# A change to a kernel

A Trainium2 kernel in raw Bass. Each change is traced through the code before it is run; then its result is given, and at the end why.

## The reference

~~~python
import numpy as np
import jax
import jax.numpy as jnp
def _softmax(x, axis=-1):
    return jax.nn.softmax(x, axis=axis)
def _gelu(x):
    return jax.nn.gelu(x, approximate=True)
def _silu(x):
    return jax.nn.silu(x)
def _sigmoid(x):
    return jax.nn.sigmoid(x)
def _layernorm(x, axis=-1, eps=1e-05):
    m = jnp.mean(x, axis=axis, keepdims=True)
    v = jnp.var(x, axis=axis, keepdims=True)
    return (x - m) / jnp.sqrt(v + eps)
def _scatter_add(tgt, idx, src, axis=0):
    return tgt.at[idx].add(src)
def _segment_sum(src, seg, n):
    return jax.ops.segment_sum(src, seg, n)
kernel_name = 'mk_gnn_resnorm_d2_gnn_r8_18dec5'
def setup_inputs(seed: int=0):
    np.random.seed(seed)
    _w = jnp.asarray
    def _rec_inputs():
        import jax
        import jax.numpy as jnp
        _gk = jax.random.key(seed)
        x = 0.0001712 + 1 * jax.random.normal(jax.random.fold_in(_gk, 1), (12500, 16), jnp.float32)
        src = jax.random.randint(jax.random.fold_in(_gk, 2), (400000,), 0, 12500, jnp.int32)
        dst = jax.random.randint(jax.random.fold_in(_gk, 3), (400000,), 0, 12500, jnp.int32)
        _o = jnp.argsort(dst, stable=True)
        src = src[_o]
        dst = dst[_o]
        edge_attr_16 = 2.32446e-05 + 1 * jax.random.normal(jax.random.fold_in(_gk, 12), (400000, 16), jnp.float32)
        edge_type_8 = jax.random.randint(jax.random.fold_in(_gk, 13), (400000,), 0, 8, jnp.int32)
        return (x, src, dst, edge_attr_16, edge_type_8)
    x, src, dst, edge_attr_16, edge_type_8 = _rec_inputs()
    def _L0_gnn_setup():
        import jax, jax.numpy as jnp
        import numpy as np
        N_NODES = 6250
        N_EDGES = 62500
        IN_F = 16
        OUT_F = 16
        E_DIM = 16
        key = jax.random.key(seed)
        k1, k2, k3, k4, k5 = jax.random.split(key, 5)
        feat = jax.random.normal(k1, (N_NODES, IN_F), dtype=jnp.float32)
        efeat = jax.random.normal(k2, (N_EDGES, E_DIM), dtype=jnp.float32)
        W_e = jax.random.normal(k3, (E_DIM, IN_F * OUT_F), dtype=jnp.float32) * (1.0 / np.sqrt(E_DIM))
        b_e = jnp.zeros((IN_F * OUT_F,), dtype=jnp.float32)
        bias = jnp.zeros((OUT_F,), dtype=jnp.float32)
        src = jax.random.randint(k4, (N_EDGES,), 0, N_NODES, dtype=jnp.int32)
        dst = jax.random.randint(k5, (N_EDGES,), 0, N_NODES, dtype=jnp.int32)
        return {'feat': feat, 'efeat': efeat, 'W_e': W_e, 'b_e': b_e, 'bias': bias, 'src': src, 'dst': dst}
    _L0_gnn_all = _L0_gnn_setup()
    _L0_gnn_in = {k: v for k, v in _L0_gnn_all.items() if k in ('W_e', 'b_e', 'bias')}
    del _L0_gnn_all
    def _L1_gnn_setup():
        import jax, jax.numpy as jnp
        import numpy as np
        N_NODES = 12500
        N_EDGES = 125000
        MSG_DIM = 16
        HID_DIM = 16
        N_EDGE_TYPE = 8
        key = jax.random.key(seed)
        ks = jax.random.split(key, 9)
        features = jax.random.normal(ks[0], (N_NODES, HID_DIM), dtype=jnp.float32)
        edge_src = jax.random.randint(ks[1], (N_EDGES,), 0, N_NODES, dtype=jnp.int32)
        edge_dst = jax.random.randint(ks[2], (N_EDGES,), 0, N_NODES, dtype=jnp.int32)
        edge_type = jax.random.randint(ks[3], (N_EDGES,), 0, N_EDGE_TYPE, dtype=jnp.int32)
        edge_emb = jax.random.normal(ks[4], (N_EDGE_TYPE, MSG_DIM * HID_DIM), dtype=jnp.float32) * 0.1
        s = 1.0 / np.sqrt(HID_DIM)
        w_ih = jax.random.uniform(ks[5], (3 * HID_DIM, MSG_DIM), minval=-s, maxval=s, dtype=jnp.float32)
        w_hh = jax.random.uniform(ks[6], (3 * HID_DIM, HID_DIM), minval=-s, maxval=s, dtype=jnp.float32)
        b_ih = jax.random.uniform(ks[7], (3 * HID_DIM,), minval=-s, maxval=s, dtype=jnp.float32)
        b_hh = jax.random.uniform(ks[8], (3 * HID_DIM,), minval=-s, maxval=s, dtype=jnp.float32)
        return {'features': features, 'edge_src': edge_src, 'edge_dst': edge_dst, 'edge_type': edge_type, 'edge_emb': edge_emb, 'w_ih': w_ih, 'w_hh': w_hh, 'b_ih': b_ih, 'b_hh': b_hh}
    _L1_gnn_all = _L1_gnn_setup()
    _L1_gnn_in = {k: v for k, v in _L1_gnn_all.items() if k in ('edge_emb', 'w_ih', 'w_hh', 'b_ih', 'b_hh')}
    del _L1_gnn_all
    return {'x': x, 'src': src, 'dst': dst, 'edge_attr_16': edge_attr_16, 'edge_type_8': edge_type_8, 'L0_gnn_W_e': _L0_gnn_in['W_e'], 'L0_gnn_b_e': _L0_gnn_in['b_e'], 'L0_gnn_bias': _L0_gnn_in['bias'], 'L1_gnn_edge_emb': _L1_gnn_in['edge_emb'], 'L1_gnn_w_ih': _L1_gnn_in['w_ih'], 'L1_gnn_w_hh': _L1_gnn_in['w_hh'], 'L1_gnn_b_ih': _L1_gnn_in['b_ih'], 'L1_gnn_b_hh': _L1_gnn_in['b_hh']}
def reference(x, src, dst, edge_attr_16, edge_type_8, L0_gnn_W_e, L0_gnn_b_e, L0_gnn_bias, L1_gnn_edge_emb, L1_gnn_w_ih, L1_gnn_w_hh, L1_gnn_b_ih, L1_gnn_b_hh):
    import jax
    import jax.numpy as jnp
    def _L0_gnn_ref(feat, efeat, W_e, b_e, bias, src, dst):
        import jax, jax.numpy as jnp
        import numpy as np
        N_NODES = 6250
        N_EDGES = 62500
        IN_F = 16
        OUT_F = 16
        E_DIM = 16
        E = efeat.shape[0]
        N, in_f = feat.shape
        out_f = bias.shape[0]
        ew = (efeat @ W_e + b_e).reshape(E, in_f, out_f)
        msg = jnp.einsum('ei,eio->eo', feat[src], ew)
        summed = jax.ops.segment_sum(msg, dst, num_segments=N)
        cnt = jax.ops.segment_sum(jnp.ones((E,), feat.dtype), dst, num_segments=N)
        neigh = summed / jnp.maximum(cnt, 1.0)[:, None]
        return neigh + bias
    def _L1_gnn_ref(features, edge_src, edge_dst, edge_type, edge_emb, w_ih, w_hh, b_ih, b_hh):
        import jax, jax.numpy as jnp
        import numpy as np
        N_NODES = 12500
        N_EDGES = 125000
        MSG_DIM = 16
        HID_DIM = 16
        N_EDGE_TYPE = 8
        n_nodes = features.shape[0]
        A = edge_emb[edge_type].reshape(-1, MSG_DIM, HID_DIM)
        h_src = features[edge_src]
        msg = jnp.einsum('emh,eh->em', A, h_src)
        m = jax.ops.segment_sum(msg, edge_dst, num_segments=n_nodes)
        gi = m @ w_ih.T + b_ih
        gh = features @ w_hh.T + b_hh
        i_r, i_z, i_n = jnp.split(gi, 3, axis=-1)
        h_r, h_z, h_n = jnp.split(gh, 3, axis=-1)
        r = jax.nn.sigmoid(i_r + h_r)
        z = jax.nn.sigmoid(i_z + h_z)
        n = jnp.tanh(i_n + r * h_n)
        h_new = (1.0 - z) * n + z * features
        return h_new
    x = _layernorm(x + _L0_gnn_ref(x, edge_attr_16, L0_gnn_W_e, L0_gnn_b_e, L0_gnn_bias, src, dst), axis=-1)
    x = _layernorm(x + _L1_gnn_ref(x, src, dst, edge_type_8, L1_gnn_edge_emb, L1_gnn_w_ih, L1_gnn_w_hh, L1_gnn_b_ih, L1_gnn_b_hh), axis=-1)
    return x
_drawn_inputs = setup_inputs
def setup_inputs(seed=0):
    import zlib
    import numpy as np
    out = dict(_drawn_inputs(seed))
    spreads = {'L0_gnn_b_e': (0.0, 0.1), 'L0_gnn_bias': (0.0, 0.1)}
    factors = {}
    for name, (base, spread) in spreads.items():
        noise = np.random.default_rng([zlib.crc32(name.encode()), seed]).standard_normal(out[name].shape)
        drawn = base * np.exp(spread * noise) if base else spread * noise
        out[name] = jnp.asarray(drawn.astype(out[name].dtype))
    for name, factor in factors.items():
        out[name] = (out[name] * factor).astype(out[name].dtype)
    return out
~~~

## The kernel

This version passes the check below. Lines that stand in the diff are not repeated here, as marked.

~~~python
import concourse.bass as bass
from concourse import mybir
P = 128
F = 16
K2 = F * F
ALU = mybir.AluOpType
# ... lines 7 to 18 stand in the diff
    NB = E // BLK
    assert NB * BLK == E and NB % 2 == 1 and NB <= P and T * F == P
    R = 125
    C = N // R
    assert R * C == N
    ZW = K2 + 1 + F
# ... lines 25 to 30 stand in the diff
    h_dram = nc.dram_tensor("h_rows", [N, F], F32, kind="Internal").ap()
    span_dram = nc.dram_tensor("block_span", [NB, 2], I32, kind="Internal").ap()
    from contextlib import ExitStack
    with ExitStack() as ctx:
        def sb(name, shape, dt=F32):
            return ctx.enter_context(nc.sbuf_tensor(name, shape, dt))[tuple(slice(None) for _ in shape)]
        def ps(name, shape):
            return ctx.enter_context(nc.psum_tensor(name, shape, F32))[tuple(slice(None) for _ in shape)]
# ... lines 39 to 46 stand in the diff
        eab = [sb(f"eab{b}", [P, G, F]) for b in range(2)]
# ... lines 48 to 54 stand in the diff
        ones_row = sb("ones_row", [1, NB])
        win_f = sb("win_f", [1, NB])
        win_sum = sb("win_sum", [1, NB + 1])
        win_first = sb("win_first", [1, NB + 1], I32)
        lo_i = sb("lo_i", [P, NB, 2], I32)
        lo_f = sb("lo_f", [P, NB])
        col_i = sb("col_i", [P, P], I32)
        col_f = sb("col_f", [P, P])
        ident = sb("ident", [P, P])
        sumS = sb("sumS", [P, ZW])
        sumT = sb("sumT", [P, 3, P])
        W0 = sb("W0", [P, 3, F + 1])
        A1 = sb("A1", [P, ROWS1])
        gate_w = sb("gate_w", [ROWS1, GC])
# ... lines 69 to 77 stand in the diff
        psT = ps("psT", [P, PB])
        psR = ps("psR", [P, PB])
        psN = ps("psN", [P, 5, PB])
        s_w = sem("s_w")
        s_w0z = sem("s_w0z")
        s_const = sem("s_const")
        s_colf = sem("s_colf")
        s_dr = sem("s_dr")
        s_v = sem("s_v")
        s_span = sem("s_span")
        s_var = sem("s_var")
        s_spd = sem("s_spd")
        s_spr = sem("s_spr")
        s_meta = sem("s_meta")
        s_init = sem("s_init")
        s_agg = [sem(f"s_agg{k}") for k in range(2)]
        s_nt = sem("s_nt")
        s_nv = sem("s_nv")
        s_a = sem("s_a")
        s_h = sem("s_h")
        s_hd = sem("s_hd")
        s_ht = sem("s_ht")
        s_hc = sem("s_hc")
        s_g = sem("s_g")
# ... lines 102 to 162 stand in the diff
            sp.dma_start(A1[:, AGG1:ROWS1], A_t).then_inc(s_w, 16)
            sp.dma_start(gate_w[0:F, 0:2 * F], w_hhT[:, 0:2 * F]).then_inc(s_w, 16)
            sp.dma_start(gate_w[0:F, 3 * F:GC], w_hhT[:, 2 * F:3 * F]).then_inc(s_w, 16)
            sp.dma_start(gate_w[F:F + 1, 0:3 * F], b_ih).then_inc(s_w, 16)
            sp.dma_start(gate_w[F + 1:F + 2, 0:2 * F], b_hh[:, 0:2 * F]).then_inc(s_w, 16)
            sp.dma_start(gate_w[F + 1:F + 2, 3 * F:GC], b_hh[:, 2 * F:3 * F]).then_inc(s_w, 16)
            sp.dma_start(gate_w[AGG1:ROWS1, 0:3 * F], w_ihT).then_inc(s_w, 16)
            sp.dma_start(bias_b[:], bias[0, :].partition_broadcast(R)).then_inc(s_w, 16)
            sp.dma_start(xn[:], x.rearrange("(r c) f -> r c f", c=C)).then_inc(s_w, 16)
# ... lines 172 to 196 stand in the diff
                            ).then_inc(l["got"][buf][j], 16)
                for_each_block(pool, body)
            pool.iota(col_i[:], [[1, P]], base=0, channel_multiplier=0).then_inc(s_const, 1)
            pool.memset(ident[:], 0.0).then_inc(s_const, 1)
# ... lines 201 to 206 stand in the diff
        @block.scalar
# ... lines 208 to 232 stand in the diff
            act.activation(st[2][:], st[1][:], ACT.Sqrt, bias=eps[:, 0:1], scale=1.0 / F).then_inc(s_a, 1)
            for g in range(C // 4):
                act.wait_ge(s_ht, g + 1)
                v = nodeT[0:2 * F, 0:N].rearrange("f (r c) -> f c r", c=C)[:, 4 * g:4 * g + 4, :]
                act.copy(v, psN[0:2 * F, g % 5, 0:4 * R].rearrange("f (c r) -> f c r", r=R)).then_inc(s_hc, 1)
            evacuate(1)
            for g in range(n_gate):
                c0, c1 = 8 * g, min(8 * g + 8, C)
                act.wait_ge(s_g, g + 1)
                act.activation(rz[:, c0:c1, :],
                               psN[0:R, g % 5, 0:GC * (c1 - c0)].rearrange("r (c k) -> r c k", k=GC)[:, :, 0:2 * F],
                               ACT.Sigmoid).then_inc(s_sig, 1)
                act.wait_ge(s_gn, 2 * g + 2)
                act.activation(ya[:, c0:c1, :], ya[:, c0:c1, :], ACT.Tanh).then_inc(s_a, 1)
            act.wait_ge(s_var, 2)
            act.activation(st[2][:], st[1][:], ACT.Sqrt, bias=eps[:, 0:1], scale=1.0 / F).then_inc(s_a, 1)
        @block.tensor
        def _(pe):
# ... lines 251 to 281 stand in the diff
            sums(0)
            pe.wait_ge(s_agg[0], 1)
            for g in range(5):
                for c in range(20 * g, 20 * g + 20):
                    t = pe.transpose(psN[0:R, g, (c - 20 * g) * (F + 1):(c - 20 * g + 1) * (F + 1)],
                                     cols(nodeT[0:F + 1, :], c), ident[0:F + 1, 0:F + 1])
                t.then_inc(s_nt, 1)
            pe.wait_ge(s_h, 1)
            for g in range(C // 4):
                if g >= 5:
                    pe.wait_ge(s_hc, g - 4)
                for c in range(4 * g, 4 * g + 4):
# ... lines 294 to 302 stand in the diff
                    pe.wait_ge(s_gn, 2 * (g - 4))
                for c in range(8 * g, min(8 * g + 8, C)):
                    t = pe.matmul(psN[0:R, g % 5, (c - 8 * g) * GC:(c - 8 * g + 1) * GC],
                                  cols(nodeT, c), gate_w[:], start=True, stop=True)
                t.then_inc(s_g, 1)
        @block.vector
        def _(dve):
            steps = [0]
            def step(ins):
                steps[0] += 1
                ins.then_inc(s_v, 1)
                dve.wait_ge(s_v, steps[0])
            def bc(t, n):
                return t.unsqueeze(2).to_broadcast([t.shape[0], t.shape[1], n])
# ... lines 317 to 332 stand in the diff
                        dve.tensor_tensor(typ_hot[:], col_f[:, 0:T].unsqueeze(1).to_broadcast([P, G, T]),
                                          bc(typ[buf], T), ALU.is_equal).then_inc(l["hot"], 1)
# ... lines 335 to 363 stand in the diff
                step(dve.tensor_tensor(yb[:], ya[:], bc(st[0], F), ALU.subtract))
# ... lines 365 to 406 stand in the diff
            for g in range(5):
                dve.wait_ge(s_nt, g + 1)
                v = psN[0:R, g, 0:20 * (F + 1)].rearrange("r (c f) -> r c f", f=F + 1)
                cs = slice(20 * g, 20 * g + 20)
                step(dve.tensor_scalar(st[0][:, cs], v[:, :, F], 1.0, None, ALU.max))
                step(dve.reciprocal(st[0][:, cs], st[0][:, cs]))
                step(dve.tensor_tensor(ya[:, cs, :], v[:, :, 0:F], bc(st[0][:, cs], F), ALU.mult))
            step(dve.tensor_tensor(ya[:], ya[:], xn[:], ALU.add))
            centre_and_square()
# ... lines 416 to 422 stand in the diff
                v = psN[0:R, g % 5, 0:GC * (c1 - c0)].rearrange("r (c k) -> r c k", k=GC)
                dve.wait_ge(s_sig, g + 1)
                dve.tensor_tensor(ya[:, c0:c1, :], rz[:, c0:c1, 0:F], v[:, :, 3 * F:GC], ALU.mult).then_inc(s_gn, 1)
                dve.wait_ge(s_gn, 2 * g + 1)
                dve.tensor_tensor(ya[:, c0:c1, :], ya[:, c0:c1, :], v[:, :, 2 * F:3 * F], ALU.add).then_inc(s_gn, 1)
            dve.wait_ge(s_a, 1 + n_gate)
            hv = h[:, :, 0:F]
            step(dve.tensor_tensor(yb[:], hv, ya[:], ALU.subtract))
            step(dve.tensor_tensor(yb[:], yb[:], rz[:, :, F:2 * F], ALU.mult))
            step(dve.tensor_tensor(ya[:], ya[:], hv, ALU.add))
            step(dve.tensor_tensor(ya[:], ya[:], yb[:], ALU.add))
            centre_and_square()
            dve.wait_ge(s_a, 2 + n_gate)
            step(dve.reciprocal(st[3][:], st[2][:]))
            dve.tensor_tensor(yb[:], yb[:], bc(st[3], F), ALU.mult).then_inc(s_out, 1)
_INS = ["x", "src", "dst", "edge_attr_16", "edge_type_8", "W_e", "b_e", "bias", "A_t", "w_ihT", "w_hhT", "b_ih", "b_hh"]
def kernel(x, src, dst, edge_attr_16, edge_type_8, L0_gnn_W_e, L0_gnn_b_e, L0_gnn_bias, L1_gnn_edge_emb,
           L1_gnn_w_ih, L1_gnn_w_hh, L1_gnn_b_ih, L1_gnn_b_hh):
    import numpy as np
    import concourse.bacc as bacc
    from concourse.bass_utils import run_bass_kernel_spmd
    n_types = L1_gnn_edge_emb.shape[0]
    given = dict(
        x=x, src=src, dst=dst, edge_attr_16=edge_attr_16, edge_type_8=edge_type_8,
        W_e=np.asarray(L0_gnn_W_e).reshape(K2, F), b_e=np.asarray(L0_gnn_b_e).reshape(F, F),
        bias=np.asarray(L0_gnn_bias).reshape(1, F),
        A_t=np.asarray(L1_gnn_edge_emb).reshape(n_types, F, F).transpose(0, 2, 1).reshape(n_types * F, F),
        w_ihT=np.asarray(L1_gnn_w_ih).T, w_hhT=np.asarray(L1_gnn_w_hh).T,
        b_ih=np.asarray(L1_gnn_b_ih).reshape(1, 3 * F), b_hh=np.asarray(L1_gnn_b_hh).reshape(1, 3 * F))
    nc = bacc.Bacc("TRN2", target_bir_lowering=False, num_devices=1)
    arrays, args = {}, []
    for name in _INS:
        a = np.ascontiguousarray(given[name])
        arrays[f"in_{name}"] = a
        args.append(nc.dram_tensor(f"in_{name}", a.shape, mybir.dt.from_np(a.dtype), kind="ExternalInput").ap())
    args.append(nc.dram_tensor("out_0", x.shape, F32, kind="ExternalOutput").ap())
    build(nc, *args)
    r = run_bass_kernel_spmd(nc, [arrays], core_ids=[0])
    return r.results[0]["out_0"]
~~~

## The check

Each version is built for the chip and then run in the instruction-level simulator with its race detector on. The run must end, and the outputs must be finite and agree with the reference within bounds. A version can fail by a data race, a semaphore race, a deadlock, NaN or inf, wrong values, a read of memory that it has not written, or a refusal by the build. The simulator fills memory that was never written with NaN and refuses most reads of bytes that still belong to an earlier tile. The race detector takes semaphore waits and drains, with what follows from them, as order. Queue order serves between TensorE's matmuls and transposes, except in the row-tile case below; on another engine it does not order a compute instruction's write after an earlier compute instruction's read, whatever the distance. It also counts as data races, when nothing orders them, two engines on one PSUM bank and 32-partition quadrant, reads included; two matmuls from different row tiles of one tiling mode into one bank and quadrant; and two Pool instructions in which different Q7 cores both read or both write the same 16 partitions, the cores being counted from each operand's start partition. A wait on an engine's compute instruction covers its earlier compute instructions. Most reads of SBUF or PSUM bytes last written under another tensor's name are refused, padding included.

## Change 1, to the kernel above

~~~diff
--- before.py
+++ after.py
@@ -7,12 +7,18 @@
 ACT = mybir.ActivationFunctionType
 AX = mybir.AxisListType
 F32 = mybir.dt.float32
+F32R = mybir.dt.float32r
 I32 = mybir.dt.int32
 G = 25
-CH = 5
-NCH = G // CH
+H_PE = (5, 7)
+NCH = 5
+TC = 8
+HALF = TC // 2
 BLK = P * G
 LOG_P = 7
+def chunk_cols(k):
+    gp = G - H_PE[k]
+    return [gp * j // (NCH - 1) for j in range(NCH)] + [G]
 def build(nc, x, src, dst, ea, etype, W_e, b_e, bias, A_t, w_ihT, w_hhT, b_ih, b_hh, out):
     N, E = x.shape[0], src.shape[0]
     T = A_t.shape[0] // F
@@ -25,6 +31,8 @@
     NPAD = N + P
     AGG1 = 32
     ROWS1 = AGG1 + F
+    NG = -(-N // (TC * P))
+    HM = max(H_PE)
     n_gate = -(-C // 8)
     GC = 4 * F
     PB = 512
@@ -39,8 +47,19 @@
         def sem(name):
             return ctx.enter_context(nc.semaphore(name))
         nodeT = sb("nodeT", [ROWS1, NPAD])
-        z = [sb(f"z{b}", [P, G, ZW]) for b in range(2)]
+        z_mem = [sb(f"z{b}", [P, G * ZW]) for b in range(2)]
+        z = [m.rearrange("p (g c) -> p g c", c=ZW) for m in z_mem]
         onehot = sb("onehot", [P, G, P])
+        srcb = [sb(f"srcb{b}", [P, HM * P], I32) for b in range(2)]
+        src_mod = sb("src_mod", [P, HM * P], I32)
+        pick = sb("pick", [P, HALF, HM * P], F32R)
+        chunk_node_i = sb("chunk_node_i", [P, TC], I32)
+        chunk_node = sb("chunk_node", [P, TC])
+        table = sb("table", [P, TC, NG, F])
+        table_p = [sb(f"table_{n}", [P, TC * NG * F], F32R) for n in ("hi", "lo")]
+        grp = sb("grp", [P, HM], I32)
+        grp_hot = sb("grp_hot", [P, HM, NG])
+        cand = sb("cand", [P, HM, NG, F])
         xs = [sb(f"xs{b}", [P, G, F]) for b in range(2)]
         idx = [sb(f"idx{b}", [P, G], I32) for b in range(2)]
         dstb = [sb(f"dstb{b}", [P, G], I32) for b in range(2)]
@@ -48,7 +67,7 @@
         typ = [sb(f"typ{b}", [P, G], I32) for b in range(2)]
         typ_hot = sb("typ_hot", [P, G, T])
         rel = sb("rel", [P, G])
-        dst_rows = sb("dst_rows", [NB, BLK], I32)
+        dst_rows = z_mem[0][0:NB, 0:BLK].bitcast(I32)
         span = sb("span", [NB, 2], I32)
         span_hi = sb("span_hi", [NB, 1], I32)
         span_row = sb("span_row", [1, NB, 2], I32)
@@ -69,9 +88,8 @@
         bias_b = sb("bias_b", [R, F])
         xn = sb("xn", [R, C, F])
         h = sb("h", [R, C, 2 * F])
-        ya = sb("ya", [R, C, F])
-        yb = sb("yb", [R, C, F])
-        rz = sb("rz", [R, C, 2 * F])
+        ya, yb = (z_mem[1][0:R, k * C * F:(k + 1) * C * F].rearrange("r (c f) -> r c f", f=F) for k in range(2))
+        rz = z_mem[1][0:R, 2 * C * F:4 * C * F].rearrange("r (c f) -> r c f", f=2 * F)
         st = [sb(f"st{k}", [R, C]) for k in range(4)]
         eps = sb("eps", [R, 1])
         psM = ps("psM", [P, PB])
@@ -102,61 +120,101 @@
         s_sig = sem("s_sig")
         s_gn = sem("s_gn")
         s_out = sem("s_out")
+        s_tab = [sem(f"s_tab{k}") for k in range(2)]
+        s_split = sem("s_split")
+        s_loads = sem("s_loads")
         s_turn = sem("s_turn")
         s_done = sem("s_done")
         L = []
         for k in range(2):
             L.append(dict(
                 inp=[sem(f"l{k}_in{b}") for b in range(2)],
-                got=[[sem(f"l{k}_got{b}_{j}") for j in range(NCH)] for b in range(2)],
+                srcb=[sem(f"l{k}_srcb{b}") for b in range(2)],
+                got=[[sem(f"l{k}_got{b}_{j}") for j in range(NCH - 1)] for b in range(2)],
+                picked=sem(f"l{k}_picked"), mod=sem(f"l{k}_mod"), pick=sem(f"l{k}_pick"), cand=sem(f"l{k}_cand"),
+                grp=sem(f"l{k}_grp"), hot_g=sem(f"l{k}_hot_g"), mask=sem(f"l{k}_mask"), sel=sem(f"l{k}_sel"),
                 z=sem(f"l{k}_z"), x=sem(f"l{k}_x"), hot=sem(f"l{k}_hot"), rel=sem(f"l{k}_rel"),
                 match=sem(f"l{k}_match"), mm=sem(f"l{k}_mm"), mS=sem(f"l{k}_mS"),
                 tp=sem(f"l{k}_tp"), tS=sem(f"l{k}_tS"), res=sem(f"l{k}_res"), acc=sem(f"l{k}_acc")))
         CREDIT = 2 * NCH
         def cols(t, c):
             return t[:, c:N:C]
-        def for_each_block(eng, body):
-            with eng.Fori(0, NB // 2) as i:
+        def for_each_block(eng, body, peeled=1):
+            n = (NB - peeled) // 2
+            with eng.Fori(0, n) as i:
                 for b in range(2):
                     body(2 * i + b, b, i)
-            body(NB - 1, 0, NB // 2)
+            for b in range(2 * n, NB):
+                body(b, b % 2, b // 2)
         def windows_of(eng, b):
             n_win = eng.value_load(span_row[0:1, bass.ds(b, 1), 1:2].rearrange("p a b -> p (a b)"),
                                    min_val=1, max_val=(N - 1) // P + 1)
             first = eng.value_load(win_first[0:1, bass.ds(b, 1)], min_val=0, max_val=NB * P)
             return first, n_win
+        def windows_in_all(eng):
+            return eng.value_load(win_first[0:1, NB:NB + 1], min_val=1, max_val=NB * P)
         def for_each_window(eng, first, n_win, body):
             with eng.Fori(0, n_win) as q:
                 body(first + q, q)
         block = ctx.enter_context(nc.Block())
         @block.sync
         def _(sp):
-            blk = lambda a, b: a[bass.ds(b * BLK, BLK)].rearrange("(p g) -> p g", g=G)
+            def split(k, b, a, t, s):
+                gp, e0 = G - H_PE[k], b * BLK
+                pat = "(p g) -> p g" if len(a.shape) == 1 else "(p g) f -> p g f"
+                sp.dma_start(t[:, 0:gp], a[bass.ds(e0, P * gp)].rearrange(pat, p=P)).then_inc(s, 16)
+                sp.dma_start(t[:, gp:G], a[bass.ds(e0 + P * gp, P * H_PE[k])].rearrange(pat, p=P)).then_inc(s, 16)
             def load(k, b, buf):
                 s = L[k]["inp"][buf]
-                sp.dma_start(idx[buf][:], blk(src, b)).then_inc(s, 16)
-                sp.dma_start(dstb[buf][:], blk(dst, b)).then_inc(s, 16)
-                if k == 0:
-                    sp.dma_start(eab[buf][:], ea[bass.ds(b * BLK, BLK), :].rearrange("(p g) f -> p g f", g=G)).then_inc(s, 16)
-                else:
-                    sp.dma_start(typ[buf][:], blk(etype, b)).then_inc(s, 16)
+                split(k, b, src, idx[buf], s)
+                split(k, b, dst, dstb[buf], s)
+                split(k, b, *((ea, eab[buf]) if k == 0 else (etype, typ[buf])), s)
+            def load_srcb(k, b, buf):
+                n = P * H_PE[k]
+                sp.dma_start(srcb[buf][:, 0:n], src[bass.ds(b * BLK + BLK - n, n)].partition_broadcast(P)).then_inc(
+                    L[k]["srcb"][buf], 16)
+            def first_loads(k):
+                load(k, 0, 0)
+                load_srcb(k, 0, 0)
+                load(k, 1, 1)
+                load_srcb(k, 1, 1)
+            def load_table(k, rows):
+                whole = N // (TC * P)
+                for c in range(TC):
+                    sp.dma_start(table[:, c, 0:whole, :],
+                                 rows[0:whole * TC * P, :].rearrange("(g c p) f -> p c g f", c=TC, p=P)[:, c]).then_inc(s_tab[k], 16)
+                n0, c = whole * TC * P, 0
+                while n0 < N:
+                    m = min(P, N - n0)
+                    sp.dma_start(table[0:m, c, whole, :], rows[n0:n0 + m, :]).then_inc(s_tab[k], 16)
+                    n0, c = n0 + m, c + 1
             def edge_loads(k):
-                used = L[k]["z"]
-                with sp.Fori(0, NB // 2 - 1) as i:
+                l = L[k]
+                sp.wait_ge(l["mod"], 1)
+                load_srcb(k, 2, 0)
+                def more(b, buf, with_srcb):
+                    sp.wait_ge(l["z"], CREDIT + NCH * (b + 1))
+                    sp.sem_inc(s_loads)
+                    load(k, b + 2, buf)
+                    if with_srcb:
+                        load_srcb(k, b + 3, 1 - buf)
+                with sp.Fori(0, (NB - 3) // 2) as i:
                     for buf in range(2):
-                        sp.wait_ge(used, CREDIT + NCH * (2 * i + buf + 1))
-                        load(k, 2 * i + buf + 2, buf)
-                sp.wait_ge(used, CREDIT + NCH * (NB - 2))
-                load(k, NB - 1, 0)
-            load(0, 0, 0)
-            load(0, 1, 1)
-            sp.dma_start(dst_rows[:], dst.rearrange("(b e) -> b e", e=BLK)).then_inc(s_dr, 16)
+                        more(2 * i + buf, buf, True)
+                more(NB - 3, 0, False)
+            first_loads(0)
+            rows = dst.rearrange("(b e) -> b e", e=BLK)
+            nb16 = NB // 16 * 16
+            sp.dma_start(dst_rows[0:nb16, :], rows[0:nb16, :]).then_inc(s_dr, 16)
+            sp.dma_start(dst_rows[nb16:NB, :], rows[nb16:NB, :]).then_inc(s_dr, 16)
+            sp.wait_ge(s_init, 1)
+            load_table(0, x)
             sp.wait_ge(s_span, 1)
             sp.dma_start(span_dram, span[:]).then_inc(s_spd, 16)
             sp.wait_ge(s_spd, 16)
             sp.dma_start(span_row[:], span_dram.rearrange("(a b) c -> a b c", a=1)).then_inc(s_spr, 16)
             sp.dma_start(lo_i[:], span_dram.partition_broadcast(P)).then_inc(s_spr, 16)
-            sp.wait_ge(s_w0z, 3)
+            sp.wait_ge(s_w0z, 1)
             sp.dma_start(W0[:, 0, 0:F], W_e[0:P, :]).then_inc(s_w, 16)
             sp.dma_start(W0[:, 1, 0:F], W_e[P:2 * P, :]).then_inc(s_w, 16)
             sp.dma_start(W0[1:1 + F, 2, 0:F], b_e).then_inc(s_w, 16)
@@ -172,25 +230,28 @@
             edge_loads(0)
             sp.wait_ge(s_h, 1)
             sp.dma_start(h_dram.rearrange("(r c) f -> r c f", c=C), h[:, :, 0:F]).then_inc(s_hd, 16)
-            load(1, 0, 0)
-            load(1, 1, 1)
+            first_loads(1)
+            sp.wait_ge(s_hd, 16)
+            load_table(1, h_dram)
             edge_loads(1)
             sp.wait_ge(s_out, 1)
             sp.dma_start(out.rearrange("(r c) f -> r c f", c=C), yb[:]).then_inc(s_done, 16)
             sp.wait_ge(s_done, 16)
+        N_TAB = 16 * (TC + -(-(N % (TC * P)) // P))
         N_W = 12 * 16
         @block.gpsimd
         def _(pool):
             def gathers(k, table):
                 l = L[k]
+                cut = chunk_cols(k)
                 def body(b, buf, r):
-                    pool.wait_ge(l["inp"][buf], 48 * (r + 1))
+                    pool.wait_ge(l["inp"][buf], 96 * (r + 1))
                     if k == 0:
                         pool.wait_ge(l["x"], b + 1)
-                    for j in range(NCH):
+                    for j in range(NCH - 1):
                         pool.wait_ge(l["z"], NCH * b + j + 1)
                         pool.sem_inc(s_turn)
-                        for g in range(j * CH, j * CH + CH):
+                        for g in range(cut[j], cut[j + 1]):
                             pool.indirect_dma_start(
                                 xs[buf][:, g, :], None, table,
                                 bass.IndirectOffsetOnAxis(ap=idx[buf][:, g:g + 1], axis=0),
@@ -201,6 +262,7 @@
             pool.wait_ge(s_const, 2)
             pool.affine_select(out=ident[:], in_=ident[:], compare_op=ALU.not_equal, fill=1.0, base=0,
                                pattern=[[-1, P]], channel_multiplier=1).then_inc(s_const, 1)
+            pool.iota(chunk_node_i[:], [[P, TC]], base=0, channel_multiplier=1).then_inc(s_const, 1)
             gathers(0, x)
             pool.wait_ge(s_hd, 16)
             gathers(1, h_dram)
@@ -208,25 +270,29 @@
         def _(act):
             def evacuate(k):
                 l = L[k]
+                cut = chunk_cols(k)
+                def sums_to_rows(w):
+                    act.wait_ge(l["tp"], w + 1)
+                    if k == 0:
+                        act.copy(sumT[0:F + 1, 2, :], psT[0:F + 1, 2 * P:3 * P]).then_inc(l["tS"], 1)
+                        act.copy(sumT[:, 0:2, :].rearrange("p a b -> p (a b)"), psT[:, 0:2 * P]).then_inc(l["tS"], 1)
+                    else:
+                        act.copy(sumT[:, 0, :], psT[:, 0:P]).then_inc(l["tS"], 2)
                 def body(b, buf, r):
                     if k == 0:
-                        for j in range(NCH):
-                            act.wait_ge(l["got"][buf][j], 16 * CH * (r + 1))
+                        for j in range(NCH - 1):
+                            act.wait_ge(l["got"][buf][j], 16 * (cut[j + 1] - cut[j]) * (r + 1))
+                        act.wait_ge(l["sel"], b + 1)
                         act.copy(z[buf][:, :, K2 + 1:ZW], xs[buf][:]).then_inc(l["x"], 1)
                     def window(w, q):
-                        act.wait_ge(l["mm"], w + 1)
+                        sums_to_rows(w)
+                        act.wait_ge(l["mm"], w + 2)
                         W = ZW if k == 0 else P
                         act.copy(sumS[:, 0:W], psM[:, 0:W]).then_inc(l["mS"], 1)
-                        act.wait_ge(l["tp"], w + 1)
-                        if k == 0:
-                            act.copy(sumT[0:F + 1, 2, :], psT[0:F + 1, 2 * P:3 * P]).then_inc(l["tS"], 1)
-                            act.copy(sumT[:, 0:2, :].rearrange("p a b -> p (a b)"), psT[:, 0:2 * P]).then_inc(l["tS"], 1)
-                        else:
-                            act.copy(sumT[:, 0, :], psT[:, 0:P]).then_inc(l["tS"], 2)
                     for_each_window(act, *windows_of(act, b), window)
                 for_each_block(act, body)
+                sums_to_rows(windows_in_all(act))
             act.sem_inc(L[0]["x"], 2)
-            act.wait_ge(s_init, 2)
             act.wait_ge(s_meta, 1)
             evacuate(0)
             act.wait_ge(s_var, 1)
@@ -251,31 +317,61 @@
             def sums(k):
                 l = L[k]
                 W = ZW if k == 0 else P
+                H = H_PE[k]
+                def pick_rows(b):
+                    pe.wait_ge(l["cand"], b + 1)
+                    for half in range(2):
+                        for c in range(HALF):
+                            pe.wait_ge(l["pick"], TC * b + half * HALF + c + 1)
+                            cc = half * HALF + c
+                            for t in range(H):
+                                for part in range(2):
+                                    first = cc == 0 and part == 0
+                                    mm = pe.matmul(psN[:, t // 2, t % 2 * NG * F:(t % 2 + 1) * NG * F],
+                                                   pick[:, c, t * P:(t + 1) * P],
+                                                   table_p[part][:, cc * NG * F:(cc + 1) * NG * F],
+                                                   start=first and t % 2 == 0, stop=(cc == TC - 1 and part == 1),
+                                                   skip_group_check=True)
+                            mm.then_inc(l["picked"], 1)
+                def flush_transposes(w):
+                    pe.wait_ge(l["mS"], w + 1)
+                    if k == 0:
+                        for c in range(2):
+                            pe.transpose(psT[:, c * P:c * P + P], sumS[:, c * P:c * P + P], ident[:])
+                        pe.transpose(psT[0:F + 1, 2 * P:3 * P], sumS[:, K2:ZW], ident[:]).then_inc(l["tp"], 1)
+                    else:
+                        pe.transpose(psT[:, 0:P], sumS[:, 0:P], ident[:]).then_inc(l["tp"], 1)
+                def flush_result(w):
+                    pe.wait_ge(l["tS"], 2 * w + 2)
+                    pe.wait_ge(l["acc"], w + 2)
+                    if k == 0:
+                        for c in range(2):
+                            pe.matmul(psR[0:F + 1, 0:P], W0[:, c, :], sumT[:, c, :], start=(c == 0), stop=False)
+                        pe.matmul(psR[0:F + 1, 0:P], W0[0:F + 1, 2, :], sumT[0:F + 1, 2, :],
+                                  start=False, stop=True).then_inc(l["res"], 1)
+                    else:
+                        pe.matmul(psR[0:ROWS1, 0:P], A1[:], sumT[:, 0, :], start=True, stop=True).then_inc(l["res"], 1)
                 def body(b, buf, r):
                     if k == 0:
                         pe.wait_ge(l["x"], b + 3)
                     def window(w, q):
+                        flush_transposes(w)
                         pe.wait_ge(l["match"], w + 1)
                         for g in range(G):
                             mm = pe.matmul(psM[:, 0:W], onehot[:, g, :], z[buf][:, g, 0:W],
                                            start=(g == 0), stop=(g == G - 1))
                         mm.then_inc(l["mm"], 1)
-                        pe.wait_ge(l["mS"], w + 1)
-                        if k == 0:
-                            for c in range(2):
-                                pe.transpose(psT[:, c * P:c * P + P], sumS[:, c * P:c * P + P], ident[:])
-                            pe.transpose(psT[0:F + 1, 2 * P:3 * P], sumS[:, K2:ZW], ident[:]).then_inc(l["tp"], 1)
-                            pe.wait_ge(l["tS"], 2 * w + 2)
-                            for c in range(2):
-                                pe.matmul(psR[0:F + 1, 0:P], W0[:, c, :], sumT[:, c, :], start=(c == 0), stop=False)
-                            pe.matmul(psR[0:F + 1, 0:P], W0[0:F + 1, 2, :], sumT[0:F + 1, 2, :],
-                                      start=False, stop=True).then_inc(l["res"], 1)
-                        else:
-                            pe.transpose(psT[:, 0:P], sumS[:, 0:P], ident[:]).then_inc(l["tp"], 1)
-                            pe.wait_ge(l["tS"], 2 * w + 2)
-                            pe.matmul(psR[0:ROWS1, 0:P], A1[:], sumT[:, 0, :], start=True, stop=True).then_inc(l["res"], 1)
+                        flush_result(w)
                     for_each_window(pe, *windows_of(pe, b), window)
-                for_each_block(pe, body)
+                    if not (isinstance(b, int) and b + 2 >= NB):
+                        pick_rows(b + 2)
+                pe.wait_ge(s_split, k + 1)
+                pick_rows(0)
+                pick_rows(1)
+                for_each_block(pe, body, peeled=3)
+                w = windows_in_all(pe)
+                flush_transposes(w)
+                flush_result(w)
             pe.wait_ge(s_const, 3)
             pe.wait_ge(s_w, N_W)
             pe.wait_ge(s_meta, 1)
@@ -294,9 +390,9 @@
                     t = pe.transpose(psN[0:2 * F, g % 5, (c - 4 * g) * R:(c - 4 * g + 1) * R],
                                      h[:, c, :], ident[0:R, 0:R])
                 t.then_inc(s_ht, 1)
+            pe.wait_ge(s_hc, C // 4)
             sums(1)
             pe.wait_ge(s_agg[1], 1)
-            pe.wait_ge(s_hc, C // 4)
             for g in range(n_gate):
                 if g >= 5:
                     pe.wait_ge(s_sig, g - 4)
@@ -317,16 +413,54 @@
             def aggregate(k):
                 l = L[k]
                 p0, p1 = (0, F + 1) if k == 0 else (AGG1, ROWS1)
-                at = dve.alloc_register(f"window_at{k}")
-                dve.reg_mov(at, 0)
-                def add_window(w):
+                H, cut = H_PE[k], chunk_cols(k)
+                gp = G - H
+                at1, at2 = (dve.alloc_register(f"window_at{k}_{j}") for j in range(2))
+                dve.reg_mov(at1, 0)
+                dve.reg_mov(at2, 0)
+                def add_window(w, at):
                     dve.wait_ge(l["res"], w + 1)
                     dve.wait_ge(l["acc"], w + 1)
                     v = nodeT[p0:p1, bass.ds(dve.snap(at, min_val=0, max_val=N - 1), P)]
-                    dve.tensor_tensor(v, v, psR[p0:p1, 0:P], ALU.add).then_inc(l["acc"], 1)
+                    return dve.tensor_tensor(v, v, psR[p0:p1, 0:P], ALU.add).then_inc(l["acc"], 1)
+                def source_mod(b, buf, r):
+                    dve.wait_ge(l["srcb"][buf], 16 * (r + 1))
+                    dve.tensor_scalar(src_mod[:, 0:H * P].rearrange("q (t p) -> q t p", t=H),
+                                      srcb[buf][:, 0:H * P].rearrange("q (p t) -> q t p", t=H), TC * P - 1, None,
+                                      ALU.bitwise_and).then_inc(l["mod"], 1)
+                    dve.wait_ge(l["mod"], b + 1)
+                def pick_columns(b, half):
+                    for c in range(HALF):
+                        dve.wait_ge(l["picked"], TC * b + half * HALF + c + 1)
+                        dve.tensor_scalar(pick[:, c, 0:H * P], src_mod[:, 0:H * P],
+                                          chunk_node[:, half * HALF + c:half * HALF + c + 1], None,
+                                          ALU.is_equal).then_inc(l["pick"], 1)
+                def select_rows(b, buf, r):
+                    dve.wait_ge(l["inp"][buf], 96 * (r + 1))
+                    dve.tensor_scalar(grp[:, 0:H], idx[buf][:, gp:G], LOG_P + 3, None,
+                                      ALU.arith_shift_right).then_inc(l["grp"], 1)
+                    dve.wait_ge(l["grp"], b + 1)
+                    dve.tensor_tensor(grp_hot[:, 0:H, :], col_f[:, 0:NG].unsqueeze(1).to_broadcast([P, H, NG]),
+                                      bc(grp[:, 0:H], NG), ALU.is_equal).then_inc(l["hot_g"], 1)
+                    dve.wait_ge(l["hot_g"], b + 1)
+                    dve.wait_ge(l["picked"], HALF + TC * (b + 1))
+                    for t0, t1 in ((0, H // 2 * 2), (H // 2 * 2, H)):
+                        if t1 > t0:
+                            nbank, m = -(-(t1 - t0) // 2), min(t1 - t0, 2) * NG
+                            last = dve.tensor_tensor(
+                                cand[:, t0:t1].rearrange("p t g f -> p (t g) f").rearrange("p (k m) f -> p k m f", m=m),
+                                psN[:, t0 // 2:t0 // 2 + nbank, 0:m * F].rearrange("p k (m f) -> p k m f", f=F),
+                                grp_hot[:, t0:t1].rearrange("p t g -> p (t g)").rearrange("p (k m) -> p k m", m=m)
+                                .unsqueeze(3).to_broadcast([P, nbank, m, F]), ALU.mult)
+                    last.then_inc(l["cand"], 1)
+                    dve.wait_ge(l["cand"], b + 2)
+                    if k == 0:
+                        dve.wait_ge(l["x"], b + 1)
+                    dve.tensor_reduce(xs[buf][:, gp:G, :], cand[:, 0:H].rearrange("p t g f -> p t f g"),
+                                      AX.X, ALU.add).then_inc(l["sel"], 1)
                 def body(b, buf, r):
                     first, n_win = windows_of(dve, b)
-                    dve.wait_ge(l["inp"][buf], 48 * (r + 1))
+                    dve.wait_ge(l["inp"][buf], 96 * (r + 1))
                     dve.wait_ge(l["rel"], b + first + 1)
                     dve.tensor_scalar(rel[:], dstb[buf][:], lo_f[:, bass.ds(b, 1)], None, ALU.subtract).then_inc(l["rel"], 1)
                     if k == 1:
@@ -335,29 +469,53 @@
                         dve.wait_ge(l["hot"], b + 1)
                     coef, n = (eab[buf], F) if k == 0 else (typ_hot, T)
                     for j in range(NCH):
-                        g = slice(j * CH, j * CH + CH)
-                        dve.wait_ge(l["got"][buf][j], 16 * CH * (r + 1))
+                        g, m = slice(cut[j], cut[j + 1]), cut[j + 1] - cut[j]
+                        if j < NCH - 1:
+                            dve.wait_ge(l["got"][buf][j], 16 * m * (r + 1))
+                        else:
+                            dve.wait_ge(l["sel"], b + 1)
                         dve.tensor_tensor(
                             z[buf][:, g, 0:n * F].rearrange("p g (k i) -> p g k i", i=F),
-                            coef[:, g, :].unsqueeze(3).to_broadcast([P, CH, n, F]),
-                            xs[buf][:, g, :].unsqueeze(2).to_broadcast([P, CH, n, F]), ALU.mult).then_inc(l["z"], 1)
+                            coef[:, g, :].unsqueeze(3).to_broadcast([P, m, n, F]),
+                            xs[buf][:, g, :].unsqueeze(2).to_broadcast([P, m, n, F]), ALU.mult).then_inc(l["z"], 1)
                     lo = dve.value_load(span_row[0:1, bass.ds(b, 1), 0:1].rearrange("p a b -> p (a b)"),
                                         min_val=0, max_val=N - 1)
                     def window(w, q):
-                        add_window(w)
-                        dve.reg_mov(at, lo + q * P)
+                        dve.wait_ge(l["mm"], w + 1)
                         dve.wait_ge(l["rel"], b + w + 2)
                         dve.tensor_tensor(onehot[:], col_f[:].unsqueeze(1).to_broadcast([P, G, P]),
                                           bc(rel, P), ALU.is_equal).then_inc(l["match"], 1)
                         dve.wait_ge(l["match"], w + 1)
                         dve.tensor_scalar(rel[:], rel[:], float(P), None, ALU.subtract).then_inc(l["rel"], 1)
+                        add_window(w, at2)
+                        dve.reg_mov(at2, dve.snap(at1, min_val=0, max_val=N - 1))
+                        dve.reg_mov(at1, lo + q * P)
                     for_each_window(dve, first, n_win, window)
-                for_each_block(dve, body)
-                last = dve.value_load(win_first[0:1, NB:NB + 1], min_val=1, max_val=NB * P)
-                dve.wait_ge(l["res"], last + 1)
-                dve.wait_ge(l["acc"], last + 1)
-                v = nodeT[p0:p1, bass.ds(dve.snap(at, min_val=0, max_val=N - 1), P)]
-                dve.tensor_tensor(v, v, psR[p0:p1, 0:P], ALU.add).then_inc(s_agg[k], 1)
+                    more = not (isinstance(b, int) and b + 2 >= NB)
+                    if more:
+                        source_mod(b + 2, buf, r + 1)
+                        pick_columns(b + 2, 0)
+                    if not (isinstance(b, int) and b + 1 >= NB):
+                        select_rows(b + 1, 1 - buf, r + buf)
+                    if more:
+                        pick_columns(b + 2, 1)
+                dve.wait_ge(s_tab[k], N_TAB)
+                rows = table[:].rearrange("p c g f -> p (c g f)")
+                step(dve.tensor_copy(table_p[0][:], rows))
+                step(dve.tensor_tensor(table_p[1][:], rows, table_p[0][:], ALU.subtract))
+                dve.sem_inc(s_split, 1)
+                for b in range(2):
+                    source_mod(b, b, 0)
+                    pick_columns(b, 0)
+                    pick_columns(b, 1)
+                    if b == 0:
+                        select_rows(0, 0, 0)
+                for_each_block(dve, body, peeled=3)
+                last = windows_in_all(dve)
+                add_window(last, at2)
+                add_window(last + 1, at1)
+                dve.wait_ge(l["acc"], last + 3)
+                dve.sem_inc(s_agg[k], 1)
             def centre_and_square():
                 step(dve.tensor_reduce(st[0][:], ya[:], AX.X, ALU.add))
                 step(dve.tensor_scalar(st[0][:], st[0][:], 1.0 / F, None, ALU.mult))
@@ -365,42 +523,50 @@
                 step(dve.tensor_tensor(ya[:], yb[:], yb[:], ALU.mult))
                 step(dve.tensor_reduce(st[1][:], ya[:], AX.X, ALU.add))
                 dve.sem_inc(s_var, 1)
-            dve.wait_ge(s_dr, 16)
-            step(dve.tensor_reduce(span[:, 0:1], dst_rows[:], AX.X, ALU.min))
-            step(dve.tensor_reduce(span_hi[:], dst_rows[:], AX.X, ALU.max))
-            dve.tensor_tensor(span_hi[:], span_hi[:], span[:, 0:1], ALU.subtract).then_inc(s_init, 1)
-            dve.wait_ge(s_init, 1)
-            dve.tensor_scalar(span_hi[:], span_hi[:], LOG_P, None, ALU.arith_shift_right).then_inc(s_init, 1)
-            dve.wait_ge(s_init, 2)
-            step(dve.tensor_scalar(span[:, 1:2], span_hi[:], 1.0, None, ALU.add))
-            dve.sem_inc(s_span, 1)
-            dve.memset(W0[:], 0.0).then_inc(s_w0z, 1)
-            dve.wait_ge(s_w0z, 1)
-            dve.memset(W0[0:1, 2, F:F + 1], 1.0).then_inc(s_w0z, 1)
+            for l in L:
+                dve.sem_inc(l["z"], CREDIT)
+                dve.sem_inc(l["picked"], HALF)
+                dve.sem_inc(l["cand"], 1)
+                dve.sem_inc(l["mm"], 1)
+                dve.sem_inc(l["acc"], 1)
+                dve.sem_inc(l["rel"], 1)
+            step(dve.memset(table[:], 0.0))
+            dve.sem_inc(s_init, 1)
+            step(dve.memset(W0[:], 0.0))
+            step(dve.memset(W0[0:1, 2, F:F + 1], 1.0))
             dve.memset(A1[:], 0.0)
-            dve.memset(gate_w[:], 0.0).then_inc(s_w0z, 1)
+            step(dve.memset(gate_w[:], 0.0))
+            dve.sem_inc(s_w0z, 1)
             dve.memset(ones_row[:], 1.0)
             dve.memset(win_sum[:], 0.0)
             dve.memset(eps[:], 1e-5)
             dve.memset(h[:], 0.0)
             dve.memset(nodeT[:], 0.0)
+            step(dve.memset(sumS[:], 0.0))
             step(dve.memset(psR[:], 0.0))
-            for b in range(2):
-                dve.memset(z[b][:, :, K2:K2 + 1], 1.0)
             step(dve.memset(h[:, :, F:F + 2], 1.0))
-            dve.wait_ge(s_spr, 32)
-            dve.tensor_copy(win_f[:], span_row[0:1, :, 1])
-            dve.tensor_copy(lo_f[:], lo_i[:, :, 0])
             dve.wait_ge(s_const, 1)
             step(dve.tensor_copy(col_f[:], col_i[:]))
+            dve.wait_ge(s_const, 4)
+            step(dve.tensor_copy(chunk_node[:], chunk_node_i[:]))
+            dve.wait_ge(s_dr, 32)
+            step(dve.tensor_reduce(span[:, 0:1], dst_rows[:], AX.X, ALU.min))
+            step(dve.tensor_reduce(span_hi[:], dst_rows[:], AX.X, ALU.max))
+            step(dve.tensor_tensor(span_hi[:], span_hi[:], span[:, 0:1], ALU.subtract))
+            step(dve.tensor_scalar(span_hi[:], span_hi[:], LOG_P, None, ALU.arith_shift_right))
+            step(dve.tensor_scalar(span[:, 1:2], span_hi[:], 1.0, None, ALU.add))
+            dve.sem_inc(s_span, 1)
+            for b in range(2):
+                step(dve.memset(z[b][:, :, K2:K2 + 1], 1.0))
+            dve.wait_ge(s_spr, 32)
+            step(dve.tensor_copy(win_f[:], span_row[0:1, :, 1]))
+            step(dve.tensor_copy(lo_f[:], lo_i[:, :, 0]))
             step(dve.tensor_tensor_scan(win_sum[:, 1:NB + 1], ones_row[:], win_f[:], 0.0, ALU.mult, ALU.add))
             step(dve.tensor_copy(win_first[:], win_sum[:]))
             dve.sem_inc(s_meta, 1)
-            for l in L:
-                dve.sem_inc(l["z"], CREDIT)
+            for l in L[0:1]:
                 dve.sem_inc(l["res"], 1)
-                dve.sem_inc(l["acc"], 1)
-                dve.sem_inc(l["rel"], 1)
+                dve.sem_inc(l["mS"], 1)
             aggregate(0)
             dve.wait_ge(s_w, N_W)
             step(dve.tensor_tensor(xn[:], xn[:], bias_b[:].unsqueeze(1).to_broadcast([R, C, F]), ALU.add))
@@ -416,7 +582,10 @@
             dve.wait_ge(s_a, 1)
             step(dve.reciprocal(st[3][:], st[2][:]))
             dve.tensor_tensor(h[:, :, 0:F], yb[:], bc(st[3], F), ALU.mult).then_inc(s_h, 1)
+            step(dve.memset(sumS[:], 0.0))
             step(dve.memset(psR[:], 0.0))
+            dve.sem_inc(L[1]["res"], 1)
+            dve.sem_inc(L[1]["mS"], 1)
             aggregate(1)
             for g in range(n_gate):
                 c0, c1 = 8 * g, min(8 * g + 8, C)
~~~

### Trace

1. The hunks, in order.
- Constants: `F32R`, `H_PE=(5,7)`, `NCH=5`, `TC=8`, `HALF=4`, `chunk_cols`. `NG`=13, `HM`=7.
- SBUF: `z_mem` with views. New `srcb`, `src_mod`, `pick`, `chunk_node_i`, `chunk_node`, `table`, `table_p`, `grp`, `grp_hot`, `cand`. `dst_rows` aliases `z_mem[0]`; `ya`, `yb`, `rz` alias `z_mem[1]`.
- Semaphores: `s_tab`, `s_split`, `s_loads`, and per layer `srcb`, `picked`, `mod`, `pick`, `cand`, `grp`, `hot_g`, `mask`, `sel`.
- Sync: split loads (96 per block), broadcast sources, table loads.
- Pool: four gathered chunks, plus an iota.
- ACT and PE: the window pipeline is skewed; PE picks rows into `psN`.
- DVE: add lags two windows; mod, pick and select are added; start-up is reordered; `sumS` is cleared per layer.

2. Space, in bytes per partition. z 54600, onehot 12800, srcb 7168, src_mod 3584, pick 14336, table 6656, table_p 13312, cand 5824, grp_hot 364, xs+eab 6400, nodeT 50512, typ_hot 800, xn+h 19200, lo 1500, col and ident 1536, sums 2628, weights 652, st 1600. These make 203472. Index buffers, rows and small tiles add about 3880, giving about 207350. Against about 208 KiB some 5.5 KB is left, which covers modest padding. PSUM remains 8 banks.

3. Do the aliases fit and keep their bytes? `ya`, `yb`, `rz` need 4·100·16 = 6400 of 25·273 = 6825 floats; `dst_rows` needs 3200. `dst_rows` is loaded (`s_dr` 32) and reduced under `step` before `memset(z[b][:, :, K2:K2 + 1], 1.0)`, and ACT's first z write waits `s_meta`. Layer 0's `ya` destroys z[1]'s ones column, but layer 1 reads only columns 0:128, all rewritten. `ya` is first written after `s_nt`, which PE raises after `s_agg[0]`, so PE's reads of z[1] are over. `rz` is written after `s_g`, likewise after layer 1's matmuls. The tensor name is unchanged, so no foreign-name read arises.

4. Window skew. Initial values: `mm`=1, `acc`=1, `res`=1, `mS`=1, sumS and psR zero.
- w=0: PE transposes zero sumS (`mS`≥1), matmuls, `mm`=2. ACT copies psT (`tp`≥1), then psM (`mm`≥2), giving `mS`=2. DVE `add_window(0)` adds zero psR and makes `acc`=2; `flush_result(0)` waits `acc`≥2, then `res`=2.
- Middle w: `flush_result(w)` carries window w-1, and `add_window(w)` reads window w-2 at `at2`. The code moves `at1` into `at2` before setting `at1`, so positions agree.
- End: `add_window(last, at2)`, then `add_window(last + 1, at1)` with `res`≥last+2, and the final wait `acc`≥last+3 = 1+last+2. All counts match.

5. Reuse in that pipeline. psM is rewritten after `mS`≥w+1, which is ACT's copy of w-1. psT is rewritten after PE waited `tS`≥2w. sumT is rewritten after `tp`≥w+1; the earlier result matmuls precede that transpose on PE, and the Trainium skill's TensorE page says matmuls complete in program order. sumS is rewritten after the same wait. `onehot` is rewritten after `mm`≥w+1. psR: `acc` and `res` alternate the engines. Each bank is closed.

6. Can the ring of `pick` overrun? With `picked` starting at 4, write index i waits picked≥i+1, hence i-3 PE groups finished, exactly the slot's last user. PE waits `pick`≥i+1. psN: `select_rows(b)` waits picked≥4+8(b+1), all groups of b. PE's `pick_rows(b+1)` waits `cand`≥b+2, raised by the multiply of b (and the multiply before it on DVE). No bank is touched by both at once: `picked` and `cand` order them.

7. Deadlock among picks. Body b of DVE: `pick_columns(b+2,0)` needs PE's second half of b+1, issued at the end of PE body b-1 and dependent on columns and select from DVE body b-1. Then `select_rows(b+1)` needs the same block. Then `pick_columns(b+2,1)` needs half 0 of b+2, at the end of PE body b, after windows whose DVE part is already done and with `cand` already b+3. The prologue puts `select_rows(0)` before block 1's columns, so PE's `cand`≥2 is met. Peeled 122 still prepares 124; 123 selects 124; 124 nothing. No cycle.

8. Does accumulation into two halves of one bank hold? t even starts at chunk 0 and clears the bank's bits. t odd has no start, finds clear bits and overwrites; later chunks add. This is the idiom on the skill's PSUM page: first flag only on the first matmul of the bank, disjoint columns 0:208 and 208:416. Banks used reach 3 for H=7.

9. Indices. Node n = (8g+c)·128+p; `src & 1023` = 128c+p matches `chunk_node`, and `idx >> 10` gives g. `src_mod` element t·128+p takes source p·H+t, as `split` lays the tail. The table tail: 212 rows load as 128 and 84, `N_TAB`=160, and the rest is zeroed before `s_init`.

10. Loads. `more(b)` waits z≥10+5(b+1): block b's consumers, gathers included, are done before its buffers refill. srcb for b+3 replaces b+1, whose mod ran in body b-1; `load_srcb(2)` waits `mod`≥1. The last are 124 in both. Counts 96(r+1) and 16(r+1) are full totals with one round in flight.

11. DVE self-hazards. In the block bodies `src_mod` is rewritten after the window's `rel` and `match` waits, which cover the earlier pick reads; in the prologue the waits of `select_rows(0)` cover them. grp, grp_hot and cand each have a wait between. xs tail writes wait `x`≥b+1, ACT's copy of b-2. Gathers write columns 0:gp, select the rest. ACT waits both `got` and `sel`.

12. Layer turn. `pe.wait_ge(s_hc, C // 4)` precedes `sums(1)`, so ACT's psN reads precede the picks. `load_table(1)` waits `s_hd`. Initial increments of `mm`, `picked`, `mS` from DVE precede the others' via `s_split`, `s_meta` or data.

13. Operands: picks and split tables are written by DVE as F32R before PE reads them; hi plus lo preserves precision. The residual doubt is the builder's view of F32R and of the 4-dimensional patterns, on which the Trainium skill does not say enough. The riskiest access is DVE's psN read beside PE's picks, closed by `picked` and `cand`. The forecast is a pass.

Verdict before the run: it passes the check (chance of passing: 78 in 100).

### Result

The version passed the check.

## Why change 1 passed

A near version gave wrong values:

~~~text
output 0 (12500, 16): relative error 4.307e-01 (under 2e-2 is asked for); farthest at (6791, 1): 1.9339609146118164 for -2.048184871673584
~~~

From that version to this one:

~~~diff
--- before.py
+++ after.py
@@ -426,5 +426,6 @@
                 def source_mod(b, buf, r):
                     dve.wait_ge(l["srcb"][buf], 16 * (r + 1))
-                    dve.tensor_scalar(src_mod[:, 0:H * P], srcb[buf][:, 0:H * P], TC * P - 1, None,
+                    dve.tensor_scalar(src_mod[:, 0:H * P].rearrange("q (t p) -> q t p", t=H),
+                                      srcb[buf][:, 0:H * P].rearrange("q (p t) -> q t p", t=H), TC * P - 1, None,
                                       ALU.bitwise_and).then_inc(l["mod"], 1)
                     dve.wait_ge(l["mod"], b + 1)
~~~

The easiest place to break is the order of the picked edges, fixed by code alone. `split` loads the last `P * H_PE[k]` edges of a block as "(p g)", so column `gp + t` of partition p holds edge p·H + t of that tail. `load_srcb` broadcasts the same sources flat. PE takes `pick[:, c, t * P:(t + 1) * P]` as the stationary operand, so output row p for t comes from element t·128 + p. `source_mod` must therefore move flat element p·H + t to t·128 + p. The two views, "q (t p) -> q t p" on the output and "q (p t) -> q t p" on the input, do so.

The near version lacks both views and copies straight across. The two orders then agree only at (t, p) = (0, 0) and (H−1, 127): 2 of 640 edges for H = 5, and 2 of 896 for H = 7. `grp` still comes from `idx`, so each other edge generally gets its own group combined with another edge's position within the group: a real but wrong table row, or a zero row. All counts and waits stay met, so nothing but the values can show it. The message fits: relative error 4.307e-01, with 1.93 against −2.05 at (6791, 1). Runs on a chip: not run.

The trace in hindsight. The forecast was right. Step 9 decided it: "src_mod element t·128+p takes source p·H+t, as `split` lays the tail" is exactly what the near version loses. Steps 4, 6 and 7 recount correctly: `acc` ends at last + 3, the `pick` ring trails by four groups, and blocks 122 to 124 are peeled. The bytes in step 2 add up to 203472 + 3880 = 207352. Step 13 left the builder's acceptance of F32R and the four-dimensional patterns open, and called the precision sufficient without a bound; the pass settles these for the build, the simulator and this check's tolerance. Step 2's guess on padding is settled too: it fits.

To carry over. When a gather is replaced by a one-hot matmul, check that the index order used to build the stationary columns matches the partition and column layout in which the edge data were loaded, since a mismatch leaves every semaphore count intact.
